# Two transformer layers with cross-attention and top-2 mixture-of-experts feed-forward

A Trainium2 kernel in Tile, and a series of changes to it. Each change is traced through the code, then its result is given.

The kernel runs two layers over four batches of 512 tokens, each an attention over a 1024-row context followed by a routed expert feed-forward. TensorE computes projections, scores and transposes into PSUM tiles from three pools, VectorE and ScalarE evacuate them, and GpSimd does constants, indirect scatters and some elementwise work. Routing is a generator, `route_steps`, that normalises a batch, computes gate logits, picks the top two experts, places the rows and scatters them into the DRAM tile `rows`. The function `moe` then walks 128-row tiles sorted by expert, with expert weights in a ring of three slots. Tile orders the accesses to its tiles, `after` adds explicit edges, among them those where DRAM rows pass between transfers, and the PE queue, and in the expert phases the SP queue, follow the written order.

## The inputs

The reference program's inputs, by name, type and shape:

~~~text
x: float32 [4, 512, 256]
ctx_1024: float32 [4, 1024, 256]
mask_BxSxS2_bf1: bool [4, 512, 1024]
L0_xattn_w_sim: float32 [768]
L0_xattn_b_sim: float32 [1]
L0_xattn_W_qv: float32 [1024, 256]
L0_xattn_b_qv: float32 [256]
L0_ffn_gate_w: float32 [12, 256]
L0_ffn_expert_bias: float32 [12]
L0_ffn_w1: float32 [8, 512, 256]
L0_ffn_w2: float32 [8, 256, 512]
L1_xattn_Wq: float32 [256, 256]
L1_xattn_Wkv: float32 [256, 512]
L1_xattn_Wo: float32 [256, 256]
L1_ffn_Wg: float32 [256, 8]
L1_ffn_alpha: float32 [8]
L1_ffn_ln_w: float32 [8, 256]
L1_ffn_ln_b: float32 [8, 256]
L1_ffn_fc1_w: float32 [8, 256, 1024]
L1_ffn_fc1_b: float32 [8, 1024]
L1_ffn_fc2_w: float32 [8, 1024, 256]
L1_ffn_fc2_b: float32 [8, 256]
~~~

## The kernel

This version passes the check below. Parts that the changes do not touch are left out, as marked.

~~~python
from contextlib import ExitStack
import concourse.bass as bass
import concourse.tile as tile
from concourse import mybir
from concourse.masks import make_identity, make_upper_triangular
from concourse._compat import with_exitstack
F32 = mybir.dt.float32
BF16 = mybir.dt.bfloat16
I32 = mybir.dt.int32
U8 = mybir.dt.uint8
AF = mybir.ActivationFunctionType
ALU = mybir.AluOpType
AX = mybir.AxisListType
PSUM = bass.MemoryType.PSUM
P = 128
NB = 4
S = 512
NT = S // P
M = 1024
NJ = M // P
D = 256
NC = D // P
NH = 4
HD = 64
EX = 8
ET0 = 12
FF0 = 512
FF1 = 1024
EPS = 1e-5
REGION = NB * S
ROW = D + 2
TILES = NB * S * 2 // P + EX - 1
RING = 3
W1ROW = NC * FF1 + 2 * NC + FF1 // P
ATT_SCALE = 0.125
MASKED = 3.0e38
LEAST = -1.0e38
TAKEN = -3.0e38
AMONG = (2, 1, 1, 2, 0)
QUERIES = 0
AHEAD = (2, 2)
PIECES = (2, 1, 1, 2, 1, 3)
LEFT = 4 * sum(AHEAD) - sum(PIECES) - 2
GROUPS = ((28, 32), (35 - sum(AHEAD), 37 - sum(AHEAD)))
@with_exitstack
def two_layers(ctx: ExitStack, tc: tile.TileContext, io, out):
    nc = tc.nc
    const = ctx.enter_context(tc.tile_pool(name="const", bufs=1))
    res = ctx.enter_context(tc.tile_pool(name="res", bufs=1))
    k8 = ctx.enter_context(tc.tile_pool(name="k8", bufs=6))
    big = ctx.enter_context(tc.tile_pool(name="big", bufs=2))
    k4 = ctx.enter_context(tc.tile_pool(name="k4", bufs=12))
    sm = ctx.enter_context(tc.tile_pool(name="sm", bufs=4))
    ps_s = ctx.enter_context(tc.tile_pool(name="ps_s", bufs=2, space=PSUM))
    ps_t = ctx.enter_context(tc.tile_pool(name="ps_t", bufs=2, space=PSUM))
    ps_m = ctx.enter_context(tc.tile_pool(name="ps_m", bufs=2, space=PSUM))
    dram = ctx.enter_context(tc.tile_pool(name="dram", bufs=1, space=bass.MemoryType.DRAM))
    def t8(shape, name, dt=F32):
        return k8.tile(shape, dt, tag="k8", name=name)
    def t4(shape, name, dt=F32):
        return k4.tile(shape, dt, tag="k4", name=name)
    def tbig(name):
        return big.tile([P, NJ, S], F32, tag="big", name=name)
    def tsmall(shape, tag, dt=F32):
        return sm.tile(shape, dt, tag=tag, name=tag, bufs=2 if tag[:3] in ("rt_", "tp_", "tt_") else None)
    def score_ps(name):
        return ps_s.tile([P, 2, 512], F32, tag="s", name=name)
    def tr_ps(name):
        return ps_t.tile([P, 512], F32, tag="t", name=name)
    def mm_ps(name):
        return ps_m.tile([P, 512], F32, tag="m", name=name)
    ident = const.tile([P, P], F32, tag="ident", name="ident")
    make_identity(nc, ident)
    ones = const.tile([P, P], F32, tag="ones", name="ones")
    nc.gpsimd.memset(ones, 1.0)
    eps = const.tile([P, 1], F32, tag="eps", name="eps")
    nc.gpsimd.memset(eps, EPS)
    desc_i = const.tile([P, ET0], I32, tag="desc_i", name="desc_i")
    nc.gpsimd.iota(desc_i, [[-1, ET0]], base=ET0, channel_multiplier=0)
    desc = const.tile([P, ET0], F32, tag="desc", name="desc")
    nc.gpsimd.tensor_copy(desc, desc_i)
    before = const.tile([P, P], F32, tag="before", name="before")
    make_upper_triangular(nc, before, 1.0, diag=False)
    token_i = const.tile([P, NB * NT + 1], I32, tag="token_i", name="token_i")
    nc.gpsimd.iota(token_i, [[P, NB * NT + 1]], base=0, channel_multiplier=1)
    token = const.tile([P, NB * NT + 1], F32, tag="token", name="token")
    nc.gpsimd.tensor_copy(token, token_i)
    spare = token[:, NB * NT : NB * NT + 1]
    spare_neg = const.tile([P, 1], F32, tag="spare_neg", name="spare_neg")
    nc.gpsimd.tensor_scalar(spare_neg, spare, -1.0, None, ALU.mult)
    base_i = const.tile([P, ET0], I32, tag="base_i", name="base_i")
    nc.gpsimd.iota(base_i, [[REGION, ET0]], base=0, channel_multiplier=0)
    base = const.tile([P, ET0], F32, tag="base", name="base")
    nc.gpsimd.tensor_copy(base, base_i)
    tile_i = const.tile([P, TILES], I32, tag="tile_i", name="tile_i")
    nc.gpsimd.iota(tile_i, [[1, TILES]], base=0, channel_multiplier=0)
    tile_f = const.tile([P, TILES], F32, tag="tile_f", name="tile_f")
    nc.gpsimd.tensor_copy(tile_f, tile_i)
    rows = dram.tile([EX * REGION, ROW], F32, tag="rows", name="rows")
    ys = dram.tile([2 * NB * S, D], F32, tag="ys", name="ys")
    zeros = const.tile([P, ROW], F32, tag="zeros", name="zeros")
    nc.gpsimd.memset(zeros, 0.0)
    flat = out.rearrange("b s d -> (b s) d")
    written = []
    def after(a, b, why):
        info = mybir.DependencyInfo(mybir.DependencyClass.Sync, mybir.DependencyReason.DATA)
        tc.add_manual_dep(a.ins, b.ins.name, info, reason=why)
    def small(name, shape, src, queue=nc.sync):
        t = const.tile(shape, F32, tag=name, name=name)
        queue.dma_start(out=t, in_=src)
        return t
    nc.scalar.activation(const.tile([P, 1], F32, tag="root", name="root"), eps, AF.Sqrt, bias=eps)
    x = []
    ctxT = []
    ctxn = {}
    def load_ctxn(b):
        t = t8([P, NJ, D], f"ctxn_{b}")
        nc.sync.dma_start(out=t, in_=io["ctx"][b].rearrange("(j p) d -> p j d", p=P))
        ctxn[b] = t
    def load_x(b):
        t = res.tile([P, NT, D], F32, tag=f"x{b}", name=f"x_{b}")
        nc.sync.dma_start(out=t, in_=io["x"][b].rearrange("(t p) d -> p t d", p=P))
        x.append(t)
    def load_ctxT(b):
        t = res.tile([P, NC, M], F32, tag=f"ctxT{b}", name=f"ctxT_{b}")
        ctxT.append(t)
        return nc.sync.dma_start(out=t, in_=io["ctxT"][b].rearrange("(c p) m -> p c m", p=P))
    load_x(0)
    wsim = small("wsim", [P, 3, NC], io["w_sim"], nc.scalar)
    bsim = small("bsim", [P, 1], io["b_sim"].partition_broadcast(P), nc.scalar)
    bqv = small("bqv", [P, D], io["b_qv"].partition_broadcast(P), nc.gpsimd)
    wsim_row = small("wsim_row", [P, D], io["w_sim_row"].partition_broadcast(P), nc.gpsimd)
    load_ctxT(0)
    load_x(1)
    load_ctxn(0)
    wqv = t8([P, 8, D], "wqv")
    nc.sync.dma_start(out=wqv, in_=io["W_qv"].rearrange("(k p) d -> p k d", p=P))
    load_ctxT(1)
    for b in range(2, NB):
        load_x(b)
        last_load = load_ctxT(b)
    gate_w = small("gate_w", [P, NC, ET0], io["gate_wT"].rearrange("(c p) e -> p c e", p=P))
    gate_b = small("gate_b", [ET0, 1], io["expert_bias"])
    wg = small("wg", [P, NC, EX], io["Wg"].rearrange("(c p) e -> p c e", p=P))
    alpha = small("alpha", [P, EX], io["alpha"].partition_broadcast(P))
    fc2b = small("fc2b", [EX, D], io["fc2_b"])
    wq = small("wq", [P, NC, D], io["Wq"].rearrange("(c p) n -> p c n", p=P))
    wkv = small("wkv", [P, NC, 2 * D], io["Wkv"].rearrange("(c p) n -> p c n", p=P))
    wo = small("wo", [P, NC, D], io["Wo"].rearrange("(c p) n -> p c n", p=P))
    fills = []
    for e in range(EX):
        i = nc.gpsimd.dma_start(
            out=rows[e * REGION : (e + 1) * REGION, :].rearrange("(p k) r -> p k r", p=P),
            in_=zeros.unsqueeze(1).to_broadcast([P, REGION // P, ROW]),
        )
        after(i, last_load, "the first loads go before")
        fills.append(i)
    ys_fill = nc.gpsimd.dma_start(
        out=ys[:, :].rearrange("(p k) d -> p k d", p=P),
        in_=zeros[:, 0:D].unsqueeze(1).to_broadcast([P, 2 * NB * S // P, D]),
    )
    after(ys_fill, last_load, "the first loads go before")
    last_norm = []
    def layernorm(src, name, behind=None):
        st = tsmall([P, NT, 6], "ln_st")
        mv = tsmall([P, NT, 2], "ln_mv")
        for t in range(NT):
            i = nc.vector.bn_stats(out=st[:, t, :], in_=src[:, t, :])
            if behind is not None:
                after(i, behind, "a transfer does not hold up what VectorE has to do before")
            nc.vector.bn_aggr(out=mv[:, t, :], in_=st[:, t, :])
        sd = tsmall([P, NT], "ln_sd")
        nc.scalar.activation(sd, mv[:, :, 1], AF.Sqrt, bias=eps)
        rs = tsmall([P, NT], "ln_rs")
        nc.vector.reciprocal(rs, sd)
        dst = t4([P, NT, D], name)
        for t in range(NT):
            i = nc.vector.tensor_scalar(
# ... lines 179 to 181 left out
        return dst
    def transposed(src, name):
        for c in range(NC):
            pt = tr_ps(f"{name}_{c}")
            for t in range(NT):
                nc.tensor.transpose(pt[:, bass.ts(t, P)], src[:, t, bass.ts(c, P)], ident)
            yield c, pt
    def to_sbuf(dst, src, name, only=None):
        for c, pt in transposed(src, name):
            if only is not None:
                L1.turned = only(dst[:, c, :], pt)
            elif c % 2 == 0:
                nc.vector.tensor_copy(dst[:, c, :], pt)
            else:
                nc.scalar.copy(dst[:, c, :], pt)
        return dst
    def softmax_exp(dst, src, scale, negmax):
        tot = tsmall([P, 1], "sx_tot")
        nc.scalar.activation(dst, src, AF.Exp, bias=negmax, scale=scale, accum_out=tot)
        rt = tsmall([P, 1], "sx_rt")
        nc.vector.reciprocal(rt, tot)
        nc.vector.tensor_scalar(dst, dst, rt, None, ALU.mult)
    def turn_probs(dst, p, t, name):
        for g in range(2):
            pt = tr_ps(f"{name}_{g}")
            for j in range(4):
                nc.tensor.transpose(pt[:, bass.ts(j, P)], p[:, bass.ts(4 * g + j, P)], ident)
            d = dst[:, 4 * g : 4 * g + 4, bass.ts(t, P)]
            s = pt.rearrange("p (j n) -> p j n", n=P)
            if g == 0:
                nc.vector.tensor_copy(d, s)
            else:
                nc.scalar.copy(d, s)
    def sim_norm(b, behind=None):
        return dict(b=b, xn=layernorm(x[b], f"xn0_{b}", behind))
    def sim_prep(st):
        b, xn = st["b"], st["xn"]
        eT = t4([P, NC, S], f"eT_{b}")
        qT = t4([P, NC, S], f"q0T_{b}")
        for c, pt in transposed(xn, f"eTp_{b}"):
            st["scaled"] = nc.vector.tensor_copy(eT[:, c, :], pt)
            scaled = nc.scalar.activation(
                qT[:, c, :], pt, AF.Identity, bias=wsim[:, 1, c : c + 1], scale=wsim[:, 2, c : c + 1]
            )
        i = nc.gpsimd.tensor_tensor(x[b], x[b], bqv.unsqueeze(1).to_broadcast([P, NT, D]), ALU.add)
        after(i, scaled, "not beside VectorE's copies")
        st.update(eT=eT, qT=qT, negmax=tsmall([P, NT], "s0_negmax"))
    def sim_rows(st):
        b, xn = st["b"], st["xn"]
        r = tsmall([P, NT], "s0_r")
        for t in range(NT):
            junk = t4([P, D], f"junk_{b}_{t}")
            nc.vector.tensor_tensor_reduce(
                junk, xn[:, t, :], wsim_row, 1.0, 0.0, ALU.mult, ALU.add, r[:, t : t + 1]
            )
        st["r"] = r
# ... lines 238 to 252 left out
    def sim_finish(st):
# ... lines 254 to 264 left out
        def attend(c):
            op = mm_ps(f"hq_{b}_{c}")
            for j in range(NJ):
                nc.tensor.matmul(
                    op, ctxn[b][:, j, bass.ts(c, P)], aT[:, j, :], start=(j == 0), stop=(j == NJ - 1)
                )
            nc.scalar.copy(hq[:, c, :], op)
            st["attended"] = nc.vector.tensor_tensor(eh[:, c, :], op, eT[:, c, :], ALU.mult)
# ... lines 273 to 291 left out
        hr = sm.tile([1, D], F32, tag="b0_hr", name=f"b0_hr_{b}", bufs=1)
        nc.vector.tensor_scalar(hr, hp[0:1, 0:D], rt, None, ALU.mult)
        ops = {}
        def products(t, k, last):
            if not last:
                ops[t] = mm_ps(f"hcq_{b}_{t}")[:, 0:D]
            op = ops[t]
            for c in range(NC):
                for i, (l, w) in enumerate(k):
                    nc.tensor.matmul(
                        op, l[:, c, bass.ts(t, P)], w(c), start=(not last and c == 0 and i == 0),
                        stop=(last and c == NC - 1),
                    )
# ... lines 305 to 313 left out
        weff = sm.tile([P, NC, D], F32, tag="weff", name=f"weff_{b}", bufs=1)
# ... lines 315 to 328 left out
        def scores(b, t):
            ps[b, t] = sim_scores(st[b], t)
        def turns(b, t):
            if t == 0:
                st[b]["aT"] = tbig(f"a0T_{b}")
            turn_probs(st[b]["aT"], ps.pop((b, t)), t, f"a0t_{b}_{t}")
        def step():
            if route is not None:
                next(route)
# ... lines 338 to 390 left out
    def ctx_room(k, shape, name):
        return res.tile(shape, F32, tag=f"ctxT{k}", name=name)
    def mha_kv(b, st):
# ... lines 394 to 424 left out
        yield
    def mha_kvs(sts, bs):
        for b in bs:
            sts[b] = {}
            yield from mha_kv(b, sts[b])
    def mha_mask(b):
        mask = t4([P, NT, M], f"mask_{b}", U8)
        nc.gpsimd.dma_start(out=mask, in_=io["mask"][b].rearrange("(t p) m -> p t m", p=P))
        return mask
    def mha_bias(st, t):
        if t == 0:
            st["mbias"] = t8([P, NT, M], f"mbias_{st['b']}", BF16)
        return nc.vector.tensor_scalar(
            st["mbias"][:, t, :], st["mask"][:, t, :], 1.0, MASKED, ALU.subtract, ALU.mult
        )
    def mha_q(st):
        b = st["b"]
        xn = layernorm(x[b], f"xn2_{b}")
        nc.scalar.activation(const.tile([P, 1], F32, tag="exp", name="exp"), xn[:, 0, 0:1], AF.Exp)
        yield
        xT = t4([P, NC, S], f"xn2T_{b}")
        for c, pt in transposed(xn, f"xn2Tp_{b}"):
            if c == 0:
                st["turned"] = nc.vector.tensor_copy(xT[:, c, :], pt)
            else:
                nc.scalar.copy(xT[:, c, :], pt)
        yield
        st["qT"] = t4([P, NC, S], f"q2T_{b}")
        for n in range(NC):
            op = mm_ps(f"q_{b}_{n}")
            for c in range(NC):
                nc.tensor.matmul(
                    op, wq[:, c, bass.ts(n, P)], xT[:, c, :], start=(c == 0), stop=(c == NC - 1)
                )
            nc.scalar.copy(st["qT"][:, n, :], op)
        yield
    def mha_q_pieces(b, sts):
        st = sts[b]
        def behind(i):
            after(i, sts[b - 1]["unit"], "a piece to a unit")
# ... lines 465 to 498 left out
    def mha_scores(st, n, t):
# ... lines 500 to 509 left out
        tot = sm.tile([P, 2], F32, tag="s2_tot", name=f"s2_tot_{b}_{n}_{t}", bufs=6)
# ... lines 511 to 521 left out
    def mha_turn(aT, p, name, ev):
        for g in range(2):
            pt = tr_ps(f"{name}_{g}")
            for j in range(4):
                nc.tensor.transpose(pt[:, bass.ts(j, P)], p[:, bass.ts(4 * g + j, P)], ident)
            d = aT[:, 512 * g : 512 * g + 512]
            if ev + g == 0:
                nc.vector.tensor_copy(d, pt)
            else:
                nc.scalar.copy(d, pt)
    def mha_turns(st, n, t, ps):
        b = st["b"]
        aT = tbig(f"a2T_{b}_{n}_{t}").rearrange("p (r k) s -> p r (k s)", r=2)
        for r, p in enumerate(ps):
            yield aT
            mha_turn(aT[:, r, :], p, f"a2t_{b}_{n}_{t}_{r}", r)
        yield
    def mha_values(st, n, t, aT, tot):
        b = st["b"]
        op2 = mm_ps(f"o_{b}_{n}_{t}")
        op = op2[:, 0:P]
        rs = sm.tile([P, 2, HD], F32, tag="s2_rs", name=f"s2_rs_{b}_{n}_{t}", bufs=3)
        nc.gpsimd.tensor_copy(rs, tot.unsqueeze(2).to_broadcast([P, 2, HD]))
        for j in range(NJ):
            for r in range(2):
                nc.tensor.matmul(
                    op[r * HD : r * HD + HD, :], st["v"][:, j, bass.ts(2 * n + r, HD)], aT[:, r, bass.ts(j, P)],
                    start=(j == 0), stop=(j == NJ - 1),
                )
        if n == 0:
            st["oT"] = sm.tile([P, NC, P], F32, tag="weff", name=f"oT_{b}_{t}", bufs=1)
        nc.tensor.transpose(op2[:, P : 2 * P], rs.rearrange("p r h -> p (r h)"), ident)
        rT = sm.tile([P, P], F32, tag="s2_rT", name=f"s2_rT_{b}_{n}_{t}", bufs=2)
        nc.scalar.copy(rT, op2[:, P : 2 * P])
        nc.vector.tensor_tensor(st["oT"][:, n, :], op, rT, ALU.mult)
    def mha_out(st, t):
        b = st["b"]
        op = mm_ps(f"wo_{b}_{t}")[:, 0:D]
        for c in range(NC):
            nc.tensor.matmul(op, st["oT"][:, c, :], wo[:, c, :], start=(c == 0), stop=(c == NC - 1))
        return nc.vector.tensor_tensor(x[b][:, t, :], op, x[b][:, t, :], ALU.add)
    def layer1_attention(sts):
        units = []
        for b in range(NB):
            units += [(b, t, n) for t in range(NT) for n in range(NC)]
        ps, aTs = {}, {}
        routes, queries = {}, None
        kvs = mha_kvs(sts, (NB - 1,))
        done = None
        for i in range(len(units) + 4):
            if i < len(units):
                b, t, n = units[i]
                ps[i] = mha_scores(sts[b], n, t)
                unit = sts[b]
                if i + 1 < len(units) and units[i + 1][0] > 0 and units[i + 1][2] == 0:
                    bias = mha_bias(sts[units[i + 1][0]], units[i + 1][1])
                    after(bias, done, "a piece to a unit")
                done = sts[b]["unit"]
            if i < 3:
                next(kvs)
            if 0 <= i - 2 < len(units):
                b, t, n = units[i - 2]
                turns = mha_turns(sts[b], n, t, ps[i - 2][0])
                aTs[i - 2] = next(turns)
                next(turns)
            if 11 <= i < 15:
                next(kvs)
            if 0 <= i - 4 < len(units):
                b, t, n = units[i - 4]
                if n == NC - 1:
                    added = mha_out(sts[b], t)
            if 0 <= i - 3 < len(units):
                b, t, n = units[i - 3]
                mha_values(sts[b], n, t, aTs.pop(i - 3), ps.pop(i - 3)[1])
            for route in routes.values():
                next(route, None)
            if pending and (i < len(units) or i % 2 == 1):
                scatter_pending(2, unit["unit"] if i < len(units) else added)
# ... lines 600 to 633 left out
        return slots, tiles
    def top2(lg, ne, pick):
        shape = [P, NT, ne]
        by_e = desc[:, ET0 - ne :].unsqueeze(1).to_broadcast(shape)
        def over(v):
            return v.unsqueeze(2).to_broadcast(shape)
        m = []
        l = lg
        for k in range(2):
            mk = tsmall([P, NT], f"tp_m{k}")
            nc.vector.tensor_reduce(mk, l, AX.X, ALU.max)
            o = pick[:, k]
            nc.vector.tensor_tensor(o, l, over(mk), ALU.is_equal)
            nc.vector.tensor_tensor(o, o, by_e, ALU.mult)
            at = tsmall([P, NT], f"tp_at{k}")
            nc.vector.tensor_reduce(at, o, AX.X, ALU.max)
            nc.vector.tensor_tensor(o, o, over(at), ALU.is_equal)
            m.append(mk)
            if k == 0:
                l = tsmall(shape, "tp_l")
                nc.vector.scalar_tensor_tensor(l, o, TAKEN, lg, ALU.mult, ALU.add)
        d = tsmall([P, NT], "tp_d")
        nc.vector.tensor_tensor(d, m[1], m[0], ALU.subtract)
        e = tsmall([P, NT], "tp_e")
        nc.scalar.activation(e, d, AF.Exp)
        den = tsmall([P, NT], "tp_den")
        nc.vector.tensor_scalar(den, e, 1.0, None, ALU.add)
        w = tsmall([P, 2, NT], "tp_w")
        nc.vector.reciprocal(w[:, 0], den)
        nc.vector.tensor_tensor(w[:, 1], e, w[:, 0], ALU.mult)
        return w
    class Layer:
        def __init__(self, n, ne, nf, w, bias):
            self.n, self.ne, self.nf, self.w, self.bias = n, ne, nf, w, bias
            self.run = []
            self.state = {}
            self.done = None
            self.table = None
            self.first = (0, 0, 0) if n == 0 else (0, 0, 1)
            self.spread = []
            self.held = const.tile([P, RING], F32, tag=f"held{n}", name=f"held{n}")
            for s, e in enumerate(self.first):
                nc.gpsimd.memset(self.held[:, s : s + 1], float(e))
    L0 = Layer(0, ET0, FF0 // P, gate_w, gate_b)
    L1 = Layer(1, EX, FF1 // P, wg, None)
    scatters, row_loads, y_stores = [], [], []
    pending = []
    def scatter_pending(n, behind=None):
        for f, k, t in pending[:n]:
            i = f(k, t)
            if behind is not None:
                after(i, behind, "a few scatters with each unit")
        del pending[:n]
    def route_norm(L, b):
# ... lines 688 to 692 left out
        sd = tsmall([P, NT], "ln_sd")
        nc.scalar.activation(sd, mv[:, :, 1], AF.Sqrt, bias=eps)
        rs = tsmall([P, NT], "ln_rs")
        nc.vector.reciprocal(rs, sd)
# ... lines 697 to 699 left out
        else:
            xn = t4([P, NT, D], f"xn3_{b}")
            v2 = tsmall([P, NT], "rt_v2")
            nc.vector.tensor_tensor(v2, mv[:, :, 1], rs, ALU.mult)
            nc.vector.tensor_tensor(v2, v2, rs, ALU.mult)
            sd2 = tsmall([P, NT], "rt_sd2")
            nc.scalar.activation(sd2, v2, AF.Sqrt, bias=eps)
            rz = tsmall([P, NT], "rt_rz")
            nc.vector.reciprocal(rz, sd2)
        for t in range(NT):
            L.normed = nc.vector.tensor_scalar(
                xn[:, t, :], x[b][:, t, :], mv[:, t, 0:1], rs[:, t : t + 1], ALU.subtract, ALU.mult
            )
        for k in range(2):
            for t in range(NT):
                if L.n == 1:
                    nc.gpsimd.tensor_scalar(buf[:, k, t, 0:D], xn[:, t, :], rz[:, t : t + 1], None, ALU.mult)
                elif k == 1:
                    nc.gpsimd.tensor_copy(buf[:, 1, t, 0:D], xn[:, t, :])
            at = token[:, b * NT : (b + 1) * NT]
            if L.n == 0 and k == 1:
                nc.gpsimd.tensor_scalar(buf[:, k, :, D], at, float(NB * S), None, ALU.add)
            else:
                nc.gpsimd.tensor_copy(buf[:, k, :, D], at)
        L.state[b] = dict(xn=xn, buf=buf)
    def route_steps(L, b):
        ne = L.ne
        route_norm(L, b)
        yield
        if L.n == 1 and b + 1 < NB:
            yield
        only = nc.vector.tensor_copy if L.n == 1 and b + 1 == NB else None
        xT = to_sbuf(t4([P, NC, S], f"xn{L.n}rT_{b}"), L.state[b]["xn"], f"xn{L.n}rTp_{b}", only)
        yield
        lt_ps = mm_ps(f"lgT{L.n}_{b}")[0:ne, :]
        for c in range(NC):
            nc.tensor.matmul(lt_ps, L.w[:, c, :], xT[:, c, :], start=(c == 0), stop=(c == NC - 1))
        lt = t4([ET0, S], f"lgTs{L.n}_{b}")[0:ne, :]
        if L.bias is not None:
            nc.vector.tensor_scalar(lt, lt_ps, L.bias, None, ALU.add)
        else:
            nc.vector.tensor_copy(lt, lt_ps)
        yield
        lgp = mm_ps(f"lg{L.n}_{b}")[:, 0 : NT * ne].rearrange("p (t e) -> p t e", e=ne)
        for t in range(NT):
            nc.tensor.transpose(lgp[:, t, :], lt[:, bass.ts(t, P)], ident[0:ne, 0:ne])
        lg = tsmall([P, NT, ne], "rt_lg")
        nc.vector.tensor_copy(lg, lgp)
        st = L.state.pop(b)
        buf, xn = st["buf"], st["xn"]
        shape = [P, 2, NT, ne]
        pick = tsmall(shape, "rt_pick")
        w = top2(lg, ne, pick)
        cnt = tsmall([P, NT, ne], "rt_cnt")
        nc.vector.tensor_tensor(cnt, pick[:, 0], pick[:, 1], ALU.add)
        yield
        if L.n == 1 and b + 1 < NB:
            yield
        pp = mm_ps(f"pos{L.n}_{b}")
        at_ps = pp[:, 0 : NT * ne].rearrange("p (t e) -> p t e", e=ne)
        tot = pp[:, NT * ne : 2 * NT * ne].rearrange("p (t e) -> p t e", e=ne)
        nc.tensor.matmul(at_ps, before, cnt, start=True, stop=True)
        nc.tensor.matmul(tot, ones, cnt, start=True, stop=True)
        r = const.tile([P, NT + 1, ne], F32, tag=f"run{L.n}{b}", name=f"run{L.n}_{b}")
        nc.vector.tensor_copy(r[:, 0, :], L.run[b - 1] if b else base[:, 0:ne])
        for t in range(NT):
            nc.vector.tensor_tensor(r[:, t + 1, :], tot[:, t, :], r[:, t, :], ALU.add)
        L.run.append(r[:, NT, :])
        at = tsmall([P, NT, ne], "rt_atp")
        nc.vector.tensor_tensor(at, at_ps, r[:, 0:NT, :], ALU.add)
        tmp = tsmall(shape, "rt_tmp")
        nc.vector.tensor_tensor(tmp, pick, at.unsqueeze(1).to_broadcast(shape), ALU.mult)
        pos = tsmall([P, 2, NT], "rt_pos")
        nc.vector.tensor_reduce(pos, tmp, AX.X, ALU.add)
# ... lines 774 to 789 left out
        def scatter(k, t):
            i = nc.gpsimd.indirect_dma_start(
                out=rows[:, :],
                out_offset=bass.IndirectOffsetOnAxis(ap=pos_i[:, k, t : t + 1], axis=0),
                in_=buf[:, k, t, :], in_offset=None,
                bounds_check=EX * REGION - 1, oob_is_err=False,
# ... lines 796 to 809 left out
            scatter_pending(2)
        if L.n == 0:
            for t in range(NT):
                xs = x[b][:, t, :]
                i = nc.vector.scalar_tensor_tensor(xs, xn[:, t, :], wz[:, t : t + 1], xs, ALU.mult, ALU.add)
                after(i, L.placed, "the rows' places first")
            yield
            return
        nc.vector.tensor_tensor(pick, pick, wk.unsqueeze(3).to_broadcast(shape), ALU.mult)
        comb = tsmall([P, NT, EX], "rt_comb")
        nc.vector.tensor_tensor(comb, pick[:, 0], pick[:, 1], ALU.add)
        yield
        cp = tr_ps(f"cT_{b}")
        for k in range(NT):
            nc.tensor.transpose(cp[0:EX, bass.ts(k, P)], comb[:, k, :], ident)
        cT = t4([EX, S], f"combT_{b}")
        nc.scalar.copy(cT, cp[0:EX, :])
        yield
        L.biased = []
        for k in range(0, NT, 2):
            if k > 0 and b + 1 < NB:
                yield
            op = mm_ps(f"b2_{b}_{k}")
            for j in range(2):
                nc.tensor.matmul(
                    op[:, bass.ts(j, D)], cT[:, bass.ts(k + j, P)], fc2b, start=True, stop=True
                )
            xs = x[b][:, k : k + 2, :]
            L.biased.append(nc.vector.tensor_tensor(xs, op.rearrange("p (j d) -> p j d", d=D), xs, ALU.add))
        written.append(
            nc.sync.dma_start(out=flat[b * S : (b + 1) * S, :].rearrange("(t p) d -> p t d", p=P), in_=x[b])
        )
        yield
    def tile_table(L):
        lim = L.run[NB - 1][:, 0:EX]
        big_shape = [P, TILES, EX]
        n = tsmall([P, EX], "tt_n")
        i = nc.vector.tensor_tensor(n, lim, base[:, 0:EX], ALU.subtract)
        after(i, L.placed, "the rows' places first")
        if L.done is not None:
            nc.vector.tensor_tensor(n, n, L.done[:, 0:EX], ALU.subtract)
# ... lines 851 to 858 left out
        for e in range(1, EX):
            nc.vector.tensor_tensor(c[:, e : e + 1], c[:, e - 1 : e], nt[:, e : e + 1], ALU.add)
        past = t4(big_shape, f"tt_past{L.n}")
        nc.vector.tensor_tensor(
            past, c.unsqueeze(1).to_broadcast(big_shape), tile_f.unsqueeze(2).to_broadcast(big_shape), ALU.is_le
        )
        ef = const.tile([P, TILES], F32, tag="tt_ef", name=f"tt_ef{L.n}")
# ... lines 866 to 874 left out
        off = const.tile([P, TILES], F32, tag="tt_off", name=f"tt_off{L.n}")
# ... lines 876 to 879 left out
        tab = const.tile([P, 3, TILES], I32, tag="tab", name=f"tab{L.n}")
# ... lines 881 to 890 left out
        left = const.tile([P, TILES], F32, tag="tt_left", name=f"tt_left{L.n}")
# ... lines 892 to 894 left out
        valid = const.tile([P, TILES], F32, tag="tt_valid", name=f"tt_valid{L.n}")
        nc.vector.tensor_scalar(valid, left, token[:, 0:1], None, ALU.is_gt)
        aside = const.tile([P, TILES], F32, tag="tt_aside", name=f"tt_aside{L.n}")
# ... lines 898 to 902 left out
        total = const.tile([1, 1], I32, tag="tt_total", name=f"tt_total{L.n}")
        nc.vector.tensor_copy(total, c[0:1, EX - 1 :])
        return tab, valid, aside, total
    def ring_slots(L, slots=None):
        loaded = {} if slots is None else slots
        slots = []
        if L.n == 0:
            for s in range(RING):
                if s % 2 == 0:
                    t = tbig(f"w0s_{s}").rearrange("p (h w) n -> p h (w n)", w=2)
                h = 2 * (s % 2)
                slots.append((t[:, h, :], t[:, h + 1, :]))
        else:
            slots = [loaded[s] if s in loaded else slot1(s) for s in range(RING)]
        for s in range(RING):
            if s not in loaded:
                for part in range(2):
                    ring_load(L, slots[s], part, slice(L.first[s], L.first[s] + 1))
        return slots
    def slot1(s):
        w1 = res.tile([P, W1ROW], F32, tag=f"ctxT{s}", name=f"w1s_{s}")
        return w1, t8([P, FF1 // P * D], f"w2s_{s}")
    def ring_load(L, slot, part, e, **kw):
        src = io[f"w{part + 1}p{L.n}"][e].rearrange("a p f -> p (a f)")
        nc.sync.dma_start(out=slot[part], in_=src, **kw)
    class Tiles:
        def __init__(self, L, slots):
            self.n, self.nf, self.slots = L.n, L.nf, slots
            self.rts, self.tos, self.hTs, self.aTs, self.use = {}, {}, {}, {}, {}
        def slot(self, i):
            return self.use[i] if i in self.use else self.slots[i % RING]
    def tile_turn(T, i, name, valid, aside, behind=None):
        n, ff = T.n, T.nf * P
        w1 = T.slot(i)[0]
        to = sm.tile([P, 1], I32, tag="to", name=f"to{n}_{name}", bufs=6)
# ... lines 938 to 956 left out
        T.hTs[i] = hT
    def tile_up(T, i, name):
        n, nf = T.n, T.nf
        ff = nf * P
        w1 = T.slot(i)[0]
        hT = T.hTs.pop(i)
        hp = score_ps(f"hp{n}_{name}")
        aT = t4([P, nf, P], f"aT{n}_{name}") if n == 0 else tbig(f"aT{n}_{name}")[:, :, 0:P]
        for f in range(nf):
            if f == nf // 2:
                yield
            o = hp[:, f // 4, bass.ts(f % 4, P)]
            for c in range(NC):
                nc.tensor.matmul(
                    o, w1[:, c * ff + f * P : c * ff + f * P + P], hT[:, c, :],
                    start=(c == 0), stop=(c == NC - 1),
                )
        if n == 0:
            nc.scalar.activation(aT.rearrange("p f n -> p (f n)"), hp[:, 0, :], AF.Silu)
        else:
            for f in range(nf):
                at = NC * ff + 2 * NC + f
                nc.scalar.activation(
                    aT[:, f, :], hp[:, f // 4, bass.ts(f % 4, P)], AF.Gelu_apprx_tanh, bias=w1[:, at : at + 1]
                )
        T.aTs[i] = aT
# ... lines 983 to 1018 left out
    def moe(L, slots, side=iter(()), first=()):
        n = L.n
        T = Tiles(L, slots)
        tab, valid, aside, total = L.table or tile_table(L)
        regs = {}
        def reg(k, i, hi):
            return nc.values_load(
                tab[0:1, k, i : i + 1], engines=[mybir.EngineType.SP], min_val=0, max_val=hi,
                skip_runtime_bounds_check_because="the table is clamped to this range where it is made",
            )
        def load_rows(i):
            rt = t4([P, ROW], f"row{n}_{i}")
            ld = nc.sync.dma_start(out=rt, in_=rows[bass.ds(reg(1, i, EX * REGION - P), P), :])
            for sc in scatters:
                after(ld, sc, "a tile's rows come from any of them")
            row_loads.append(ld)
            T.rts[i] = rt
        def load_w(i, part):
            if part == 0:
                regs[i] = (reg(0, i, EX - 1), reg(2, i, 1))
            e, chg = regs[i]
            ring_load(L, slots[i % RING], part, bass.ds(e, 1), cond=chg, bounds_check="skip_entire_dma")
        def turn(i):
            tile_turn(T, i, i, valid[:, i : i + 1], aside[:, i : i + 1])
        def up(i):
            for _ in tile_up(T, i, i):
                pass
        def down(i):
            for _ in tile_down(T, i, i):
                pass
        def run(lo, hi, at=None):
            for i in range(lo, min(lo + 2, hi)):
                load_rows(i)
            loads = [(i, part) for i in range(lo, min(lo + RING, hi)) for part in range(2)]
            for i, part in loads[:-1]:
                load_w(i, part)
            turn(lo)
            for _ in first:
                pass
            load_w(*loads[-1])
            for i in range(lo, hi + 1):
                if i < hi:
                    if i + 2 < hi:
                        load_rows(i + 2)
                    halves = tile_up(T, i, i)
                    next(halves)
                    if i == hi - 1:
                        down(i - 1)
                    for _ in halves:
                        pass
                    if i + RING < hi:
                        load_w(i + RING, 0)
                    if i + 1 < hi:
                        turn(i + 1)
                if i > lo:
                    if i != hi - 1:
                        down(i - 1)
                    if i - 1 + RING < hi:
                        load_w(i - 1 + RING, 1)
                if i >= 8:
                    next(side, None)
                if i == at:
                    used.append(
                        nc.values_load(
                            total[0:1, 0:1], engines=None, min_val=0, max_val=TILES,
                            skip_runtime_bounds_check_because="at most TILES: one tile of each expert is not full",
                        )
                    )
        def rest(k):
            if k == len(GROUPS[n]):
                return
            lo = GROUPS[n][k]
            with tc.If(used[0] > lo):
                run(lo, GROUPS[n][k + 1] if k + 1 < len(GROUPS[n]) else TILES)
                rest(k + 1)
# ... lines 1094 to 1096 left out
    def slots_ahead():
        slots = {}
        for s in (0, 2):
            slots[s] = slot1(s)
            for part in range(2):
                ring_load(L1, slots[s], part, slice(L1.first[s], L1.first[s] + 1))
        return slots
    def load_ahead():
        L1.done = const.tile([P, EX + 1], F32, tag="done", name="done")
        nc.gpsimd.memset(L1.done, 0.0)
        rts, masks = [], []
        for e, k in enumerate(AHEAD):
# ... lines 1109 to 1116 left out
            valid = const.tile([P, k], F32, tag=f"valid_ahead{e}", name=f"valid_ahead{e}")
            nc.gpsimd.tensor_scalar(valid, token[:, 0:k], d, None, ALU.is_lt)
            aside = const.tile([P, k], F32, tag=f"aside_ahead{e}", name=f"aside_ahead{e}")
# ... lines 1120 to 1124 left out
    def tiles_ahead(slots, rts, masks, behind):
        T = Tiles(L1, None)
# ... lines 1127 to 1129 left out
        def turn(j):
            T.use[j] = T.slots[which[j]]
            T.rts[j] = rts[j]
            tile_turn(T, j, names[j], *masks[j], behind)
# ... lines 1134 to 1152 left out
    def layer0_experts(route):
        slots = ring_slots(L0)
        mask = mha_mask(0)
        def biases():
            for t in range(NT):
                after(mha_bias(sts[0], t), L0.turned, "a transfer does not hold up the tiles")
                yield
        sts = {}
        kvs = mha_kvs(sts, (0, 1))
        for n in AMONG:
            for _ in range(n):
                next(kvs)
            next(route, None)
        for _ in kvs:
            pass
        sts[0]["mask"] = mask
        moe(L0, slots, biases())
        for _ in mha_kvs(sts, (2,)):
            pass
        for b in range(NB):
            if b % 2 == 0:
                yb = tbig(f"yb_{b}").rearrange("p (b k t) (w d) -> p b k (t w) d", b=2, k=2, d=D)
            y = yb[:, b % 2]
            for k in range(2):
                at = (k * NB + b) * S
                ld = nc.sync.dma_start(out=y[:, k], in_=ys[at : at + S, :].rearrange("(t p) d -> p t d", p=P))
                for i in y_stores:
                    after(ld, i, "a token's rows come from any of them")
            for k in range(2):
                if b == 0:
                    i = nc.vector.tensor_tensor(x[b], y[:, k], x[b], ALU.add)
                    after(i, sts[2]["copied"], "a transfer does not hold up the copies of the keys")
                else:
                    i = nc.vector.tensor_tensor(x[b], y[:, k], x[b], ALU.add)
                    after(i, normed, "the first batch's rows first")
            if b == 0:
                for _ in mha_q(sts[0]):
                    pass
                normed = sts[0]["turned"]
        return sts
    def layer1_experts(slots, tiles):
        moe(L1, ring_slots(L1, slots), first=tiles)
    with tc.manual_schedule(engines={mybir.EngineType.PE}):
        route = layer0_attention()
        with tc.manual_schedule(engines={mybir.EngineType.SP}):
            sts = layer0_experts(route)
        slots, tiles = layer1_attention(sts)
        with tc.manual_schedule(engines={mybir.EngineType.SP}):
            layer1_experts(slots, tiles)
def _layouts(i):
    import numpy as np
    def a(name):
        return np.asarray(i[name])
    def cols(v):
        v = v.reshape(*v.shape[:-1], v.shape[-1] // P, P)
        return np.moveaxis(v, -1, 0)
    def chunks(v):
        e, r, n = v.shape
        return v.reshape(e, r // P, P, n).transpose(0, 2, 1, 3).reshape(e, P, r // P * n)
    ctx = a("ctx_1024")
    return {
        "x": a("x"),
        "ctx": ctx,
        "ctxT": ctx.transpose(0, 2, 1),
        "mask": a("mask_BxSxS2_bf1").view(np.uint8),
        "w_sim": cols(a("L0_xattn_w_sim").reshape(3, D)),
        "b_sim": a("L0_xattn_b_sim"),
        "W_qv": a("L0_xattn_W_qv"),
        "b_qv": a("L0_xattn_b_qv"),
        "w_sim_row": a("L0_xattn_w_sim")[0:D],
        "gate_wT": a("L0_ffn_gate_w").T,
        "expert_bias": a("L0_ffn_expert_bias").reshape(ET0, 1),
        "w1p0": chunks(a("L0_ffn_w1").transpose(0, 2, 1)),
        "w2p0": chunks(a("L0_ffn_w2").transpose(0, 2, 1)),
        "Wq": a("L1_xattn_Wq"),
        "Wkv": a("L1_xattn_Wkv"),
        "Wo": a("L1_xattn_Wo"),
        "Wg": a("L1_ffn_Wg"),
        "alpha": a("L1_ffn_alpha"),
        "w1p1": np.concatenate(
            [
                chunks(a("L1_ffn_fc1_w")),
                chunks(a("L1_ffn_ln_w")[:, :, None]),
                chunks(a("L1_ffn_ln_b")[:, :, None]),
                chunks(a("L1_ffn_fc1_b")[:, :, None]),
            ],
            axis=2,
        ),
        "w2p1": chunks(a("L1_ffn_fc2_w")),
        "fc2_b": a("L1_ffn_fc2_b"),
    }
def kernel(**inputs):
# ... lines 1245 to 1247 left out
    nc = bacc.Bacc("TRN2", target_bir_lowering=False, num_devices=1)
    arrays, io = {}, {}
    for name, v in _layouts(inputs).items():
        v = np.ascontiguousarray(v)
        arrays[f"in_{name}"] = v
        io[name] = nc.dram_tensor(f"in_{name}", v.shape, mybir.dt.from_np(v.dtype), kind="ExternalInput").ap()
    out = nc.dram_tensor("out", (NB, S, D), F32, kind="ExternalOutput").ap()
# ... lines 1255 to 1259 left out
~~~

## The check

Each version is built for the chip and then run in the instruction-level simulator with its race detector on. The run must end, and the outputs must be finite and agree with the reference within bounds. A version can fail by a data race (a PSUM bank conflict among them), a semaphore race, a deadlock, NaN or inf, wrong values, a read of memory that it has not written, or a refusal by the build. The simulator fills memory that was never written with NaN and refuses most reads of bytes that still belong to an earlier tile. Tile gives a tile its slot at its first write; tiles of one tag take their slots in the order in which the code first writes them, while other ready work may be reordered; a deadlock over slots is found when the kernel is built.

## Change 1, to the kernel above

~~~diff
--- before.py
+++ after.py
@@ -30,6 +30,7 @@
 REGION = NB * S
 ROW = D + 2
 TILES = NB * S * 2 // P + EX - 1
+GROUP = 32
 RING = 3
 W1ROW = NC * FF1 + 2 * NC + FF1 // P
 ATT_SCALE = 0.125
@@ -139,9 +140,11 @@
     for b in range(2, NB):
         load_x(b)
         last_load = load_ctxT(b)
-    gate_w = small("gate_w", [P, NC, ET0], io["gate_wT"].rearrange("(c p) e -> p c e", p=P))
-    gate_b = small("gate_b", [ET0, 1], io["expert_bias"])
-    wg = small("wg", [P, NC, EX], io["Wg"].rearrange("(c p) e -> p c e", p=P))
+    gates = const.tile([P, NC, GROUP], F32, tag="gates", name="gates")
+    nc.gpsimd.memset(gates, 0.0)
+    for src, at, n in ((io["gate_wT"], 0, ET0), (io["Wg"], ET0, EX)):
+        nc.sync.dma_start(out=gates[:, :, at : at + n], in_=src.rearrange("(c p) e -> p c e", p=P))
+    gate_b = small("gate_b", [P, ET0], io["expert_bias"].partition_broadcast(P))
     alpha = small("alpha", [P, EX], io["alpha"].partition_broadcast(P))
     fc2b = small("fc2b", [EX, D], io["fc2_b"])
     wq = small("wq", [P, NC, D], io["Wq"].rearrange("(c p) n -> p c n", p=P))
@@ -663,8 +666,8 @@
         nc.vector.tensor_tensor(w[:, 1], e, w[:, 0], ALU.mult)
         return w
     class Layer:
-        def __init__(self, n, ne, nf, w, bias):
-            self.n, self.ne, self.nf, self.w, self.bias = n, ne, nf, w, bias
+        def __init__(self, n, ne, nf, at, bias):
+            self.n, self.ne, self.nf, self.at, self.bias = n, ne, nf, at, bias
             self.run = []
             self.state = {}
             self.done = None
@@ -674,8 +677,8 @@
             self.held = const.tile([P, RING], F32, tag=f"held{n}", name=f"held{n}")
             for s, e in enumerate(self.first):
                 nc.gpsimd.memset(self.held[:, s : s + 1], float(e))
-    L0 = Layer(0, ET0, FF0 // P, gate_w, gate_b)
-    L1 = Layer(1, EX, FF1 // P, wg, None)
+    L0 = Layer(0, ET0, FF0 // P, 0, gate_b)
+    L1 = Layer(1, EX, FF1 // P, ET0, None)
     scatters, row_loads, y_stores = [], [], []
     pending = []
     def scatter_pending(n, behind=None):
@@ -731,20 +734,24 @@
         only = nc.vector.tensor_copy if L.n == 1 and b + 1 == NB else None
         xT = to_sbuf(t4([P, NC, S], f"xn{L.n}rT_{b}"), L.state[b]["xn"], f"xn{L.n}rTp_{b}", only)
         yield
-        lt_ps = mm_ps(f"lgT{L.n}_{b}")[0:ne, :]
+        lt_ps = mm_ps(f"lgT{L.n}_{b}")[:, 0:P]
         for c in range(NC):
-            nc.tensor.matmul(lt_ps, L.w[:, c, :], xT[:, c, :], start=(c == 0), stop=(c == NC - 1))
-        lt = t4([ET0, S], f"lgTs{L.n}_{b}")[0:ne, :]
+            for t in range(NT):
+                nc.tensor.matmul(
+                    lt_ps[t * GROUP : t * GROUP + GROUP, :], gates[:, c, :], xT[:, c, bass.ts(t, P)],
+                    start=(c == 0), stop=(c == NC - 1),
+                )
+        lt = t4([P, P], f"lgTs{L.n}_{b}")
+        nc.vector.tensor_copy(lt, lt_ps)
+        yield
+        lgp = mm_ps(f"lg{L.n}_{b}")[:, 0:P]
+        nc.tensor.transpose(lgp, lt, ident)
+        lgp = lgp.rearrange("p (t e) -> p t e", e=GROUP)[:, :, 0:ne]
+        lg = tsmall([P, NT, ne], "rt_lg")
         if L.bias is not None:
-            nc.vector.tensor_scalar(lt, lt_ps, L.bias, None, ALU.add)
+            nc.vector.tensor_tensor(lg, lgp, L.bias.unsqueeze(1).to_broadcast([P, NT, ne]), ALU.add)
         else:
-            nc.vector.tensor_copy(lt, lt_ps)
-        yield
-        lgp = mm_ps(f"lg{L.n}_{b}")[:, 0 : NT * ne].rearrange("p (t e) -> p t e", e=ne)
-        for t in range(NT):
-            nc.tensor.transpose(lgp[:, t, :], lt[:, bass.ts(t, P)], ident[0:ne, 0:ne])
-        lg = tsmall([P, NT, ne], "rt_lg")
-        nc.vector.tensor_copy(lg, lgp)
+            nc.vector.tensor_copy(lg, lgp)
         st = L.state.pop(b)
         buf, xn = st["buf"], st["xn"]
         shape = [P, 2, NT, ne]
@@ -1221,7 +1228,7 @@
         "b_qv": a("L0_xattn_b_qv"),
         "w_sim_row": a("L0_xattn_w_sim")[0:D],
         "gate_wT": a("L0_ffn_gate_w").T,
-        "expert_bias": a("L0_ffn_expert_bias").reshape(ET0, 1),
+        "expert_bias": a("L0_ffn_expert_bias"),
         "w1p0": chunks(a("L0_ffn_w1").transpose(0, 2, 1)),
         "w2p0": chunks(a("L0_ffn_w2").transpose(0, 2, 1)),
         "Wq": a("L1_xattn_Wq"),
~~~

The router logits of both layers are now computed from one zero-padded `gates` tile, as four 32-partition groups in one PSUM tile followed by a single transpose, with `gate_b` added afterwards. Two things are to be checked: whether the four interleaved accumulation groups in `lt_ps` keep their partial sums apart, and whether the columns of `lgp` copied to `lg` are those of the layer's own gate.

`lt_ps` is 128 fp32 columns of one PSUM bank. The loop runs c = 0, 1 outside and t = 0 to 3 inside, and group t writes partitions 32t to 32t + 31, one quadrant each. `start` is set on the four matmuls with c = 0. The Trainium skill's PSUM page says that such a matmul clears written-bits only in the bank and the quadrants it writes. The start of group 1 therefore leaves group 0's bits set, every c = 1 matmul adds, and the partial sums stay apart.

After the transpose, column 32t + e of `lgp` holds gate column e for token tile t. The load loop puts `gate_wT` at columns 0 to 11 of `gates` and `Wg` at 12 to 19. `Layer` stores that offset as `at`, yet the slice is `[:, :, 0:ne]` for both layers.

L0 reads columns 0 to 11, its own. L1, with `ne` = 8, reads columns 0 to 7, which are layer 0's gate applied to layer 1's tokens. `top2` then picks experts and weights from foreign logits, so layer 1's expert sums are wrong.

Verdict: it gives wrong values.

Result: the version gave wrong values.

~~~text
output 0 (4, 512, 256): relative error 1.515e-01 (under 2e-2 is asked for); farthest at (2, 152, 232): -0.798714280128479 for 0.7525506615638733
~~~

## Change 2, to the kernel above

~~~diff
--- before.py
+++ after.py
@@ -30,6 +30,7 @@
 REGION = NB * S
 ROW = D + 2
 TILES = NB * S * 2 // P + EX - 1
+GROUP = 32
 RING = 3
 W1ROW = NC * FF1 + 2 * NC + FF1 // P
 ATT_SCALE = 0.125
@@ -139,9 +140,11 @@
     for b in range(2, NB):
         load_x(b)
         last_load = load_ctxT(b)
-    gate_w = small("gate_w", [P, NC, ET0], io["gate_wT"].rearrange("(c p) e -> p c e", p=P))
-    gate_b = small("gate_b", [ET0, 1], io["expert_bias"])
-    wg = small("wg", [P, NC, EX], io["Wg"].rearrange("(c p) e -> p c e", p=P))
+    gates = const.tile([P, NC, GROUP], F32, tag="gates", name="gates")
+    nc.gpsimd.memset(gates, 0.0)
+    for src, at, n in ((io["gate_wT"], 0, ET0), (io["Wg"], ET0, EX)):
+        nc.sync.dma_start(out=gates[:, :, at : at + n], in_=src.rearrange("(c p) e -> p c e", p=P))
+    gate_b = small("gate_b", [P, ET0], io["expert_bias"].partition_broadcast(P))
     alpha = small("alpha", [P, EX], io["alpha"].partition_broadcast(P))
     fc2b = small("fc2b", [EX, D], io["fc2_b"])
     wq = small("wq", [P, NC, D], io["Wq"].rearrange("(c p) n -> p c n", p=P))
@@ -663,8 +666,8 @@
         nc.vector.tensor_tensor(w[:, 1], e, w[:, 0], ALU.mult)
         return w
     class Layer:
-        def __init__(self, n, ne, nf, w, bias):
-            self.n, self.ne, self.nf, self.w, self.bias = n, ne, nf, w, bias
+        def __init__(self, n, ne, nf, at, bias):
+            self.n, self.ne, self.nf, self.at, self.bias = n, ne, nf, at, bias
             self.run = []
             self.state = {}
             self.done = None
@@ -674,8 +677,8 @@
             self.held = const.tile([P, RING], F32, tag=f"held{n}", name=f"held{n}")
             for s, e in enumerate(self.first):
                 nc.gpsimd.memset(self.held[:, s : s + 1], float(e))
-    L0 = Layer(0, ET0, FF0 // P, gate_w, gate_b)
-    L1 = Layer(1, EX, FF1 // P, wg, None)
+    L0 = Layer(0, ET0, FF0 // P, 0, gate_b)
+    L1 = Layer(1, EX, FF1 // P, ET0, None)
     scatters, row_loads, y_stores = [], [], []
     pending = []
     def scatter_pending(n, behind=None):
@@ -731,20 +734,24 @@
         only = nc.vector.tensor_copy if L.n == 1 and b + 1 == NB else None
         xT = to_sbuf(t4([P, NC, S], f"xn{L.n}rT_{b}"), L.state[b]["xn"], f"xn{L.n}rTp_{b}", only)
         yield
-        lt_ps = mm_ps(f"lgT{L.n}_{b}")[0:ne, :]
+        lt_ps = mm_ps(f"lgT{L.n}_{b}")[:, 0:P]
         for c in range(NC):
-            nc.tensor.matmul(lt_ps, L.w[:, c, :], xT[:, c, :], start=(c == 0), stop=(c == NC - 1))
-        lt = t4([ET0, S], f"lgTs{L.n}_{b}")[0:ne, :]
+            for t in range(NT):
+                nc.tensor.matmul(
+                    lt_ps[t * GROUP : t * GROUP + GROUP, :], gates[:, c, :], xT[:, c, bass.ts(t, P)],
+                    start=(c == 0), stop=(c == NC - 1),
+                )
+        lt = t4([P, P], f"lgTs{L.n}_{b}")
+        nc.vector.tensor_copy(lt, lt_ps)
+        yield
+        lgp = mm_ps(f"lg{L.n}_{b}")[:, 0:P]
+        nc.tensor.transpose(lgp, lt, ident)
+        lgp = lgp.rearrange("p (t e) -> p t e", e=GROUP)[:, :, L.at : L.at + ne]
+        lg = tsmall([P, NT, ne], "rt_lg")
         if L.bias is not None:
-            nc.vector.tensor_scalar(lt, lt_ps, L.bias, None, ALU.add)
+            nc.vector.tensor_tensor(lg, lgp, L.bias.unsqueeze(1).to_broadcast([P, NT, ne]), ALU.add)
         else:
-            nc.vector.tensor_copy(lt, lt_ps)
-        yield
-        lgp = mm_ps(f"lg{L.n}_{b}")[:, 0 : NT * ne].rearrange("p (t e) -> p t e", e=ne)
-        for t in range(NT):
-            nc.tensor.transpose(lgp[:, t, :], lt[:, bass.ts(t, P)], ident[0:ne, 0:ne])
-        lg = tsmall([P, NT, ne], "rt_lg")
-        nc.vector.tensor_copy(lg, lgp)
+            nc.vector.tensor_copy(lg, lgp)
         st = L.state.pop(b)
         buf, xn = st["buf"], st["xn"]
         shape = [P, 2, NT, ne]
@@ -1221,7 +1228,7 @@
         "b_qv": a("L0_xattn_b_qv"),
         "w_sim_row": a("L0_xattn_w_sim")[0:D],
         "gate_wT": a("L0_ffn_gate_w").T,
-        "expert_bias": a("L0_ffn_expert_bias").reshape(ET0, 1),
+        "expert_bias": a("L0_ffn_expert_bias"),
         "w1p0": chunks(a("L0_ffn_w1").transpose(0, 2, 1)),
         "w2p0": chunks(a("L0_ffn_w2").transpose(0, 2, 1)),
         "Wq": a("L1_xattn_Wq"),
~~~

Both layers' gate weights go into one zero-padded `gates` tile, and the logits are formed in four 32-partition groups, transposed once and sliced at `L.at`, with the bias added after the transpose. Two things are to be checked: whether each `start` flag in `lt_ps` clears only its own group's bits, and whether `L.at : L.at + ne` selects the layer's own experts for every token tile.

Each matmul into `lt_ps` has `gates[:, c, :]` as stationary operand, 128 partitions by 32 columns, and writes partitions 32t to 32t + 31. The four groups thus share one row tile and sit in four column tiles, one quadrant each. The Trainium skill's PSUM page limits the clearing of a `start` matmul to its bank and written quadrants, and lets different column tiles write one bank on disjoint partitions. The four starts at c = 0 touch only their own bits, and c = 1 adds to each group.

`gates` is zeroed, then columns 0 to 11 get `gate_wT` and 12 to 19 get `Wg`. Columns 20 to 31 stay zero, so all 128 partitions of `lt_ps` are written with finite numbers before the copy and the transpose.

Column 32t + e of `lgp` is gate column e of token tile t. `L.at : L.at + ne` is 0:12 for L0 and 12:20 for L1, inside each group of 32. `gate_b` holds the 12 biases on every partition, repeated over the four tiles, and L1 has none.

Verdict: it passes the check.

Result: the version passed the check.

## Change 3, on top of change 2

~~~diff
--- before.py
+++ after.py
@@ -146,7 +146,6 @@
         nc.sync.dma_start(out=gates[:, :, at : at + n], in_=src.rearrange("(c p) e -> p c e", p=P))
     gate_b = small("gate_b", [P, ET0], io["expert_bias"].partition_broadcast(P))
     alpha = small("alpha", [P, EX], io["alpha"].partition_broadcast(P))
-    fc2b = small("fc2b", [EX, D], io["fc2_b"])
     wq = small("wq", [P, NC, D], io["Wq"].rearrange("(c p) n -> p c n", p=P))
     wkv = small("wkv", [P, NC, 2 * D], io["Wkv"].rearrange("(c p) n -> p c n", p=P))
     wo = small("wo", [P, NC, D], io["Wo"].rearrange("(c p) n -> p c n", p=P))
@@ -567,6 +566,11 @@
         units = []
         for b in range(NB):
             units += [(b, t, n) for t in range(NT) for n in range(NC)]
+        L1.fc2b = const.tile([P, D], F32, tag="wsim_row", name="fc2b")
+        for t in range(NT):
+            nc.sync.dma_start(out=L1.fc2b[t * GROUP : t * GROUP + EX, :], in_=io["fc2_b"])
+        L1.comb = const.tile([P, NT, GROUP], F32, tag="bqv", name="comb")
+        nc.gpsimd.memset(L1.comb, 0.0)
         ps, aTs = {}, {}
         routes, queries = {}, None
         kvs = mha_kvs(sts, (NB - 1,))
@@ -823,14 +827,12 @@
             yield
             return
         nc.vector.tensor_tensor(pick, pick, wk.unsqueeze(3).to_broadcast(shape), ALU.mult)
-        comb = tsmall([P, NT, EX], "rt_comb")
-        nc.vector.tensor_tensor(comb, pick[:, 0], pick[:, 1], ALU.add)
-        yield
-        cp = tr_ps(f"cT_{b}")
-        for k in range(NT):
-            nc.tensor.transpose(cp[0:EX, bass.ts(k, P)], comb[:, k, :], ident)
-        cT = t4([EX, S], f"combT_{b}")
-        nc.scalar.copy(cT, cp[0:EX, :])
+        nc.vector.tensor_tensor(L.comb[:, :, 0:EX], pick[:, 0], pick[:, 1], ALU.add)
+        yield
+        cp = tr_ps(f"cT_{b}")[:, 0:P]
+        nc.tensor.transpose(cp, L.comb.rearrange("p t e -> p (t e)"), ident)
+        cT = t4([P, P], f"combT_{b}")
+        nc.scalar.copy(cT, cp)
         yield
         L.biased = []
         for k in range(0, NT, 2):
@@ -838,9 +840,8 @@
                 yield
             op = mm_ps(f"b2_{b}_{k}")
             for j in range(2):
-                nc.tensor.matmul(
-                    op[:, bass.ts(j, D)], cT[:, bass.ts(k + j, P)], fc2b, start=True, stop=True
-                )
+                at = slice((k + j) * GROUP, (k + j) * GROUP + EX)
+                nc.tensor.matmul(op[:, bass.ts(j, D)], cT[at, :], L.fc2b[at, :], start=True, stop=True)
             xs = x[b][:, k : k + 2, :]
             L.biased.append(nc.vector.tensor_tensor(xs, op.rearrange("p (j d) -> p j d", d=D), xs, ALU.add))
         written.append(
~~~

The `fc2_b` rows are loaded once per 32-partition group into a tile of tag `wsim_row`, and the combine weights go through one persistent padded `L1.comb` of tag `bqv` and a single transpose. Two things are to be checked: whether every reader of the earlier `wsim_row` and `bqv` tiles precedes the new first writes, and whether each batch's `L.comb` is transposed before another batch writes it.

Pool `const` has one slot per tag. The new `fc2b` is [128, 256] like the old `wsim_row`, and `comb` needs 128 fp32 of the 256 in the slot of `bqv`. The printed readers of the old tiles are `sim_rows` and `sim_prep`, in layer 0, and Tile hands over a slot after the old tile's accessors. The write of `L.comb` and its transpose are one `yield` apart, and what decides lies later, within one batch.

`op` is [128, 512] fp32, 2048 bytes per partition, exactly one bank. For k = 0 the slice `at` is 0:8 at j = 0 and 32:40 at j = 1, so the stationary `cT[at, :]` starts at partition 0 and then 32: two row tiles. Both outputs cover all 128 partitions, in columns 0 to 255 and 256 to 511.

Neither matmul reads what the other writes, both are on the PE queue, and the code puts no wait between them. The Trainium skill's TensorE page says matmuls in distinct row groups run concurrently, and its PSUM page says such writes to one bank and quadrant collide. Issue order does not separate them, so they race.

Verdict: it fails with a data race.

Result: the version failed with a data race.

~~~text
PsumBankConflict: PSUM bank conflict (core 0): PE WRITE(b2_0_0_4986) and the earlier PE WRITE(b2_0_0_4986) both use PSUM bank 7, partitions 0-31, and nothing orders them: the earlier instruction is PE instruction #1706 and engine PE is only synchronized with PE instructions through #1688. PSUM collision: two Tensor Engine matmuls from different row tiles (stationary operands at SBUF partitions 0 and 32, tiling mode 32x128) write the same PSUM bank quadrant (partitions 0-127 and 0-127) without ordering. The PE array runs different row tiles of one tiling mode concurrently; on trn2 this is NRT error 1004 (PSUM_COLLISION) at 4 or more fp32 columns per matmul and silently wrong sums at 1-2 columns. Order the two with a semaphore wait, or put them on different banks. (neuron-cc's scheduler fences such pairs, in a pass concourse does not run; Tile serializes the accesses to each PSUM bank.)
[cut]
~~~

## Change 4, on top of change 2

~~~diff
--- before.py
+++ after.py
@@ -567,6 +567,11 @@
         units = []
         for b in range(NB):
             units += [(b, t, n) for t in range(NT) for n in range(NC)]
+        L1.fc2b = const.tile([P, D], F32, tag="wsim_row", name="fc2b")
+        for t in range(NT):
+            nc.sync.dma_start(out=L1.fc2b[t * GROUP : t * GROUP + EX, :], in_=io["fc2_b"])
+        L1.comb = const.tile([P, NT, GROUP], F32, tag="bqv", name="comb")
+        nc.gpsimd.memset(L1.comb, 0.0)
         ps, aTs = {}, {}
         routes, queries = {}, None
         kvs = mha_kvs(sts, (NB - 1,))
@@ -823,14 +828,12 @@
             yield
             return
         nc.vector.tensor_tensor(pick, pick, wk.unsqueeze(3).to_broadcast(shape), ALU.mult)
-        comb = tsmall([P, NT, EX], "rt_comb")
-        nc.vector.tensor_tensor(comb, pick[:, 0], pick[:, 1], ALU.add)
-        yield
-        cp = tr_ps(f"cT_{b}")
-        for k in range(NT):
-            nc.tensor.transpose(cp[0:EX, bass.ts(k, P)], comb[:, k, :], ident)
-        cT = t4([EX, S], f"combT_{b}")
-        nc.scalar.copy(cT, cp[0:EX, :])
+        nc.vector.tensor_tensor(L.comb[:, :, 0:EX], pick[:, 0], pick[:, 1], ALU.add)
+        yield
+        cp = tr_ps(f"cT_{b}")[:, 0:P]
+        nc.tensor.transpose(cp, L.comb.rearrange("p t e -> p (t e)"), ident)
+        cT = t4([P, P], f"combT_{b}")
+        nc.scalar.copy(cT, cp)
         yield
         L.biased = []
         for k in range(0, NT, 2):
@@ -838,9 +841,8 @@
                 yield
             op = mm_ps(f"b2_{b}_{k}")
             for j in range(2):
-                nc.tensor.matmul(
-                    op[:, bass.ts(j, D)], cT[:, bass.ts(k + j, P)], fc2b, start=True, stop=True
-                )
+                at = slice((k + j) * GROUP, (k + j) * GROUP + EX)
+                nc.tensor.matmul(op[:, bass.ts(j, D)], cT[at, :], L.fc2b[at, :], start=True, stop=True)
             xs = x[b][:, k : k + 2, :]
             L.biased.append(nc.vector.tensor_tensor(xs, op.rearrange("p (j d) -> p j d", d=D), xs, ALU.add))
         written.append(
~~~

The bias matmuls now read a four-group copy of `fc2_b` in tag `wsim_row` and a single transpose of a persistent padded `L1.comb` in tag `bqv`, while the earlier `fc2b` load stays. Two things are to be checked: whether the slots of `wsim_row` and `bqv` have no reader left when the new tiles are written, and whether the two tiles named `fc2b` keep separate storage.

The printed readers of the old tiles are `sim_rows` for `wsim_row` and `sim_prep` for `bqv`, both in layer 0. The new tiles are first written in `layer1_attention`, and Tile gives them the slots once the accessors of the old tiles are done. Slots go by tag, not by name: `small` puts its `fc2b` under tag `fc2b`, while `L1.fc2b` uses tag `wsim_row`. The two have separate storage, and of the two the bias matmuls read only `L.fc2b`.

The remaining matter is the pair of matmuls into `op`. That tile is 512 fp32 per partition, one 2 KiB bank. With k = 0, j = 0 takes its eight contraction rows from partitions 0 to 7 and j = 1 from 32 to 39; with k = 2 they start at 64 and 96. Each pair spans two row tiles, and both halves write all 128 partitions of the same bank.

The Trainium skill's PSUM page makes software responsible for keeping different row tiles from accessing one bank and quadrant at the same time, whatever the columns. The second matmul has no wait on the first, and row tiles run concurrently, so the writes race.

Verdict: it fails with a data race.

Result: the version failed with a data race.

~~~text
PsumBankConflict: PSUM bank conflict (core 0): PE WRITE(b2_0_0_4988) and the earlier PE WRITE(b2_0_0_4988) both use PSUM bank 7, partitions 0-31, and nothing orders them: the earlier instruction is PE instruction #1706 and engine PE is only synchronized with PE instructions through #1688. PSUM collision: two Tensor Engine matmuls from different row tiles (stationary operands at SBUF partitions 0 and 32, tiling mode 32x128) write the same PSUM bank quadrant (partitions 0-127 and 0-127) without ordering. The PE array runs different row tiles of one tiling mode concurrently; on trn2 this is NRT error 1004 (PSUM_COLLISION) at 4 or more fp32 columns per matmul and silently wrong sums at 1-2 columns. Order the two with a semaphore wait, or put them on different banks. (neuron-cc's scheduler fences such pairs, in a pass concourse does not run; Tile serializes the accesses to each PSUM bank.)
[cut]
~~~
